# A change to a kernel

A Trainium2 kernel in raw Bass. Each change is traced through the code before it is run; then its result is given, and at the end why.

## The inputs

From the reference program:

~~~python
kernel_name = 'mk_conv_preact_d1_conv_nhwc512_f459be'
_drawn_inputs = setup_inputs
def setup_inputs(seed: int = 0):
    np.random.seed(seed)
    _w = jnp.asarray
    def _rec_inputs():
        import jax
        import jax.numpy as jnp
        _gk = jax.random.key(seed)
        x = -0.000125 + 0.9999 * jax.random.normal(jax.random.fold_in(_gk, 1), (16, 64, 64, 512), jnp.float32)
        return x
    x = _rec_inputs()
    def _L0_conv_setup():
        import jax, jax.numpy as jnp
        import numpy as np
        B, H, W, C = (16, 64, 64, 512)
        C2 = C // 2
        LN_EPS = 0.001
        key = jax.random.key(seed)
        ks = jax.random.split(key, 8)
        s = 0.02
        return {'x': jax.random.normal(ks[0], (B, H, W, C), dtype=jnp.float32), 'ch_wv_w': jax.random.normal(ks[1], (C, C2), dtype=jnp.float32) * s, 'ch_wv_b': jnp.zeros((C2,), jnp.float32), 'ch_wq_w': jax.random.normal(ks[2], (C, 1), dtype=jnp.float32) * s, 'ch_wq_b': jnp.zeros((1,), jnp.float32), 'ch_wz_w': jax.random.normal(ks[3], (C2, C), dtype=jnp.float32) * s, 'ch_wz_b': jnp.zeros((C,), jnp.float32), 'ln_gamma': jnp.ones((C,), jnp.float32), 'ln_beta': jnp.zeros((C,), jnp.float32), 'sp_wv_w': jax.random.normal(ks[4], (C, C2), dtype=jnp.float32) * s, 'sp_wv_b': jnp.zeros((C2,), jnp.float32), 'sp_wq_w': jax.random.normal(ks[5], (C, C2), dtype=jnp.float32) * s, 'sp_wq_b': jnp.zeros((C2,), jnp.float32)}
    _L0_conv_all = _L0_conv_setup()
    _L0_conv_in = {k: v for k, v in _L0_conv_all.items() if k in ('ch_wv_w', 'ch_wv_b', 'ch_wq_w', 'ch_wq_b', 'ch_wz_w', 'ch_wz_b', 'ln_gamma', 'ln_beta', 'sp_wv_w', 'sp_wv_b', 'sp_wq_w', 'sp_wq_b', )}
    del _L0_conv_all
    return {
        "x": x,
        "L0_conv_ch_wv_w": _L0_conv_in["ch_wv_w"],
        "L0_conv_ch_wv_b": _L0_conv_in["ch_wv_b"],
        "L0_conv_ch_wq_w": _L0_conv_in["ch_wq_w"],
        "L0_conv_ch_wq_b": _L0_conv_in["ch_wq_b"],
        "L0_conv_ch_wz_w": _L0_conv_in["ch_wz_w"],
        "L0_conv_ch_wz_b": _L0_conv_in["ch_wz_b"],
        "L0_conv_ln_gamma": _L0_conv_in["ln_gamma"],
        "L0_conv_ln_beta": _L0_conv_in["ln_beta"],
        "L0_conv_sp_wv_w": _L0_conv_in["sp_wv_w"],
        "L0_conv_sp_wv_b": _L0_conv_in["sp_wv_b"],
        "L0_conv_sp_wq_w": _L0_conv_in["sp_wq_w"],
        "L0_conv_sp_wq_b": _L0_conv_in["sp_wq_b"],
    }
def setup_inputs(seed=0):
    import zlib
    import numpy as np
    out = dict(_drawn_inputs(seed))
    spreads = {'L0_conv_ch_wv_b': (0.0, 1.134),
     'L0_conv_ch_wz_b': (0.0, 0.345),
     'L0_conv_ln_gamma': (1.0, 0.6),
     'L0_conv_ln_beta': (0.0, 0.8),
     'L0_conv_sp_wv_b': (0.0, 2.0),
     'L0_conv_sp_wq_b': (0.0, 2.0)}
    factors = {'L0_conv_ch_wv_w': 8.0,
     'L0_conv_ch_wq_w': 8.0,
     'L0_conv_sp_wv_w': 25.089,
     'L0_conv_sp_wq_w': 64.0}
    for name, (base, spread) in spreads.items():
        noise = np.random.default_rng([zlib.crc32(name.encode()), seed]).standard_normal(out[name].shape)
        drawn = base * np.exp(spread * noise) if base else spread * noise
        out[name] = jnp.asarray(drawn.astype(out[name].dtype))
    for name, factor in factors.items():
        out[name] = (out[name] * factor).astype(out[name].dtype)
    return out
~~~

## The kernel

This version passes the check below. Parts that the changes do not touch are left out, as marked.

~~~python
from contextlib import ExitStack
import concourse.bass as bass
from concourse import mybir
F32 = mybir.dt.float32
BF16 = mybir.dt.bfloat16
ALU = mybir.AluOpType
ACT = mybir.ActivationFunctionType
AX = mybir.AxisListType
P = 128
IMAGES, TOKENS, C = 16, 64 * 64, 512
TILES = TOKENS // P
J = C // P
D = C // 2
H = D // P
GROUP = 16
CHUNK = 8
QUAD = 4
QUADS = TILES // QUAD
CHUNKS = TILES // CHUNK
PART = 20
PARTS = (0, PART, TILES)
STRIPS = 4
SW = P // STRIPS
GN_EPS, LN_EPS = 1e-5, 1e-3
EVENTS = (
    "sum_copied", "square_col", "stat_ps", "stat_mean", "stat_group_ps", "stat_group", "stat_group_sb", "stat_m2",
    "stat_var", "rs", "wq_col", "mwq_col", "wq_diag", "wq_row",
    "max_lower", "factor", "mass_ps", "mass_sum", "mass_inv", "part_weight", "pooled_ps", "pooled_n", "pooled",
    "z_ps", "z", "z_sq", "z_var_ps", "z_var", "z_rstd", "z_gamma", "z_beta", "z_exp", "z_den", "cw", "u", "w",
    "y_cent", "y_mean", "q_ps", "q_row", "q_max", "q_exp", "q_inv", "a_ps", "a", "k_ps", "v_col",
    "shift_a", "shift_b", "shift_ps", "shift", "v_diag", "v_row", "u_diag", "u_ps", "u_row", "w_diag", "w_ps",
    "w_row",
)
PART_EVENTS = ("logits_max", "max_t", "max_one", "max_ps", "max_neg", "probs", "weighted_ps", "weighted")
class Image:
    def __init__(self, b, slot, use):
        self.b, self.slot, self.use = b, slot, use
    def at(self, count, n):
        return self.b * count + n
def comes(value):
    return not isinstance(value, int) or value > 0
def image(i, off):
    return Image(i * 2 + off, off % 2, i + off // 2)
def build(nc, x, w, out):
    ctx = ExitStack()
    with ctx:
        def sb(name, shape, dt=F32):
            return ctx.enter_context(nc.sbuf_tensor(name, shape, dt))
        def sem(name):
            return ctx.enter_context(nc.semaphore(name))
# ... lines 51 to 55 left out
        partial = sb("partial", [P, C])
        diag = sb("diag", [P, J, P])
        u_row = sb("u_row", [P, 2, C])
        w_row = sb("w_row", [P, 2, C])
# ... lines 60 to 64 left out
        ident = sb("ident", [P, P])
        ones = sb("ones", [P, P])
        block16 = sb("block16", [P, P])
        sel = sb("sel", [P, 1])
        wq_col = sb("wq_col", [P, J])
        bv_col = sb("bv_col", [P, H])
        bz_col = sb("bz_col", [P, J])
# ... lines 72 to 82 left out
        wqs = sb("wqs", [P, J])
# ... lines 84 to 92 left out
        factor = sb("factor", [P, 2])
        part_weight = sb("part_weight", [P, 2])
        mass_junk = sb("mass_junk", [P, 2])
        mass_sum = sb("mass_sum", [P, 1])
        prob = sb("prob", [P, TILES])
        mass = sb("mass", [P, 2])
        inv_mass = sb("inv_mass", [P, 1])
        pool_n = sb("pool_n", [P, J])
        pool_y = sb("pool_y", [P, J])
        bvz = sb("bvz", [P, J])
        bvz_sum = sb("bvz_sum", [P, 1])
# ... lines 104 to 114 left out
        ucol = sb("ucol", [P, J])
        wcol = sb("wcol", [P, J])
# ... lines 117 to 123 left out
        kcol = sb("kcol", [P, J])
# ... lines 125 to 133 left out
        def bank(name):
            return ctx.enter_context(nc.psum_tensor(name, [P, C], F32))
        gram_ps = bank("gram_ps")
        sum_ps = bank("sum_ps")
        weighted_ps = bank("weighted_ps")
        wq_ps = bank("wq_ps")
        v_ps = bank("v_ps")
        small = bank("small")
        part_ps = (weighted_ps, wq_ps)
        part_sums = (diag[:].rearrange("p j c -> p (j c)"), partial[:])
        gain_ps = [bank("gain0"), bank("gain1")]
        ev = {name: sem(name) for name in EVENTS + PART_EVENTS}
        loaded = [[sem(f"loaded_{s}_{k}") for k in range(QUADS)] for s in range(2)]
        stored = [sem(f"stored_{s}") for s in range(2)]
# ... lines 148 to 157 left out
        made = sem("made")
# ... lines 159 to 163 left out
        gain_done = sem("gain_done")
        scaled = sem("scaled")
        added = sem("added")
        CONSTS = 8
        xv = x.rearrange("b h w c -> b (h w) c").rearrange("b (p t) c -> b p t c", p=P)
        ov = out.rearrange("b h w c -> b (h w) c").rearrange("b (p t) c -> b p t c", p=P)
        wv_t = stage[:, 0, 0:H, :]
        wz = stage[:, 0, H:2 * H, :]
        block = ctx.enter_context(nc.Block())
        def phases(engine, phase):
            phase(None, image(0, 0), image(0, 1))
            with engine.Fori(0, (IMAGES - 2) // 2) as i:
                phase(image(i, 0), image(i, 1), image(i, 2))
                phase(image(i, 1), image(i, 2), image(i, 3))
            last = IMAGES - 1
            phase(image(last // 2, 0), image(last // 2, 1), None)
        LAST = image((IMAGES - 1) // 2, 1)
        @block.sync
        def _(sp):
            def load(img, q):
                tiles = slice(q * QUAD, (q + 1) * QUAD)
                if not (isinstance(img.b, int) and img.b < 2):
                    sp.wait_ge(scaled, img.at(TILES, QUAD * (q + 1) - 2 * TILES))
                sp.dma_start(xs[:, img.slot, tiles, :],
                             xv[bass.ds(img.b, 1), :, tiles, :].rearrange("o p t c -> (o p) t c")
                             ).then_inc(loaded[img.slot][q], 16)
            def store(img, k):
                sp.wait_ge(added, img.at(TILES, (k + 1) * CHUNK))
                sp.dma_start(ov[bass.ds(img.b, 1), :, k * CHUNK:(k + 1) * CHUNK, :].rearrange("o p t c -> (o p) t c"),
                             stage[:, k % 2, :, :]).then_inc(stored[k % 2], 16)
            def phase(prev, cur, nxt):
                def loads(lo, hi):
                    if nxt:
                        for q in range(lo, hi):
                            load(nxt, q)
                def stores(lo, hi):
                    if prev:
                        for k in range(lo, hi):
                            store(prev, k)
                loads(0, 4)
                stores(0, 2)
                loads(4, 6)
                stores(2, 3)
                loads(6, 8)
                stores(3, 4)
# ... lines 209 to 225 left out
        def _(pool):
            nc.gpsimd.memset(ident[:], 0.0).then_inc(made, 1)
            nc.gpsimd.memset(ones[:], 1.0).then_inc(made, 1)
            nc.gpsimd.memset(block16[:], 1.0 / GROUP).then_inc(made, 1)
            nc.gpsimd.memset(sel[:], 1.0 / (SW * TOKENS)).then_inc(made, 1)
            nc.gpsimd.memset(neg_row[:], -1.0).then_inc(made, 1)
            nc.gpsimd.memset(halves[:], -0.5).then_inc(made, 1)
            pool.wait_ge(made, 6)
            nc.gpsimd.affine_select(out=ident[:], in_=ident[:], compare_op=ALU.not_equal, fill=1.0, base=0,
                                    pattern=[[-1, P]], channel_multiplier=1).then_inc(made, 1)
            blocks = block16[:].rearrange("p (g e) -> p g e", e=GROUP)
            nc.gpsimd.affine_select(out=blocks, in_=blocks, compare_op=ALU.is_ge, fill=0.0, base=0,
                                    pattern=[[-GROUP, P // GROUP], [0, GROUP]], channel_multiplier=1
                                    ).then_inc(made, 1)
            pool.wait_ge(made, CONSTS)
            nc.gpsimd.affine_select(out=blocks, in_=blocks, compare_op=ALU.is_ge, fill=0.0, base=GROUP - 1,
                                    pattern=[[GROUP, P // GROUP], [0, GROUP]], channel_multiplier=-1
                                    ).then_inc(made, 1)
            def add(img, lo, hi):
                for t in range(lo, hi):
                    pool.wait_ge(scaled, img.at(TILES, t + 1))
                    pool.wait_ge(gain_done, img.at(TILES, t + 1))
                    dst = stage[:, t // CHUNK % 2, t % CHUNK, :]
                    nc.gpsimd.tensor_tensor(dst, dst, shiftb[:, t % 4, :], ALU.add).then_inc(added, 1)
            def group_power(img):
                pool.wait_ge(ev["stat_var"], img.b + 1)
                nc.gpsimd.tensor_tensor(rs[:, img.slot, :], var[:], halves[:], ALU.pow).then_inc(ev["rs"], 1)
            def layer_power(img):
                pool.wait_ge(ev["z_var"], img.b + 1)
                nc.gpsimd.tensor_tensor(zrstd[:], zvar[:], halves[:, 0:1], ALU.pow).then_inc(ev["z_rstd"], 1)
            def phase(prev, cur, nxt):
                if prev:
                    add(prev, 8, 21)
                layer_power(cur)
                if prev:
                    add(prev, 21, 32)
                add(cur, 0, 5)
                if nxt:
                    group_power(nxt)
                add(cur, 5, 8)
# ... lines 266 to 269 left out
        def _(act):
            def gains(img, lo, hi):
                for t in range(lo, hi):
                    s = gate[:, img.slot, t:t + 1]
                    if t % CHUNK == 0:
                        act.wait_ge(gate_done, img.at(CHUNKS, t // CHUNK + 1))
                    if comes(img.at(TILES, t - 3)):
                        act.wait_ge(added, img.at(TILES, t - 3))
                    nc.scalar.activation(shiftb[:, t % 4, :], w_row[:, img.slot, :], ACT.Copy, scale=s)
                    if comes(img.at(TILES, t - 1)):
                        act.wait_ge(scaled, img.at(TILES, t - 1))
                    nc.scalar.activation(gain_ps[t % 2][:], u_row[:, img.slot, :], ACT.Identity, scale=s,
                                         bias=1.0).then_inc(gain_done, 1)
            def probs(cur, h):
                act.wait_ge(ev["max_neg"], cur.at(2, h + 1))
                c = slice(PARTS[h], PARTS[h + 1])
                nc.scalar.activation(prob[:, c], logit[:, c], ACT.Exp, bias=neg_max[:, h:h + 1],
                                     accum_out=mass[:, h:h + 1]).then_inc(ev["probs"], 1)
            def sums_out(cur, h):
                act.wait_ge(ev["weighted_ps"], cur.at(2, h + 1))
                nc.scalar.activation(part_sums[h], part_ps[h][:], ACT.Copy).then_inc(ev["weighted"], 1)
            def gate_exps(img, k):
                act.wait_ge(t_dotted, img.at(TILES, (k + 1) * CHUNK))
                c = slice(k * CHUNK, (k + 1) * CHUNK)
                nc.scalar.activation(texp[:, c], tdot[:, c], ACT.Exp, scale=-1.0, bias=shift[:]
                                     ).then_inc(gate_exp, 1)
            def stats(img):
                act.wait_ge(ev["stat_ps"], img.b + 1)
                nc.scalar.activation(partial[:], sum_ps[:], ACT.Copy).then_inc(ev["sum_copied"], 1)
            def phase(prev, cur, nxt):
                if prev:
                    gate_exps(prev, 2)
                    gains(prev, 8, 18)
                probs(cur, 0)
                sums_out(cur, 0)
                probs(cur, 1)
                act.wait_ge(ev["max_lower"], cur.b + 1)
                nc.scalar.activation(factor[:], neg_max[:], ACT.Exp, scale=-1.0, bias=neg_all[:]
                                     ).then_inc(ev["factor"], 1)
                if prev:
                    gains(prev, 18, 20)
                sums_out(cur, 1)
                if prev:
                    gains(prev, 20, 22)
                    gate_exps(prev, 3)
                    gains(prev, 22, 25)
                act.wait_ge(ev["z_beta"], cur.b + 1)
                nc.scalar.activation(zexp[:], zbet[:], ACT.Exp, scale=-1.0).then_inc(ev["z_exp"], 1)
                if prev:
                    gains(prev, 25, 27)
                act.wait_ge(ev["q_max"], cur.b + 1)
                nc.scalar.activation(qrow[:], qrow[:], ACT.Exp, bias=qmax[:], accum_out=asum[:]
                                     ).then_inc(ev["q_exp"], 1)
                act.wait_ge(ev["u_ps"], cur.b + 1)
                nc.scalar.activation(u_row[:, cur.slot, :], weighted_ps[:], ACT.Copy).then_inc(ev["u_row"], 1)
                if prev:
                    gains(prev, 27, 28)
                act.wait_ge(ev["w_ps"], cur.b + 1)
                nc.scalar.activation(w_row[:, cur.slot, :], weighted_ps[:], ACT.Copy).then_inc(ev["w_row"], 1)
                if prev:
                    gains(prev, 28, 32)
                act.wait_ge(ev["shift"], cur.b + 1)
                gate_exps(cur, 0)
                gains(cur, 0, 2)
                gate_exps(cur, 1)
                gains(cur, 2, 5)
                if nxt:
                    stats(nxt)
                gains(cur, 5, 8)
# ... lines 339 to 345 left out
        def _(pe):
            pe.wait_ge(made, CONSTS + 1)
            def gram(img, lo, hi):
                for t in range(lo, hi):
                    if t % QUAD == 0:
                        pe.wait_ge(loaded[img.slot][t // QUAD], img.use * 16 + 16)
                    if t == 0:
                        if comes(img.at(1, 0)):
                            pe.wait_ge(ev["square_col"], img.at(1, 0))
                        if comes(img.at(1, 0)):
                            pe.wait_ge(ev["sum_copied"], img.at(1, 0))
                    tile = xs[:, img.slot, t, :]
                    s = (t % STRIPS) * SW
                    nc.tensor.matmul(sum_ps[s:s + SW, :], ones[:, 0:SW], tile, start=t < STRIPS,
                                     stop=t >= TILES - STRIPS)
                    for j in range(J):
                        cols = slice(j * P, (j + 1) * P)
                        last = nc.tensor.matmul(gram_ps[:, cols], tile[:, cols], tile[:, cols],
                                                start=t == 0 and j == 0, stop=t == TILES - 1 and j == J - 1,
                                                skip_group_check=True)
                    if t == TILES - 1:
                        last.then_inc(ev["stat_ps"], 1)
            def row(dst, column_diag):
                return nc.tensor.matmul(dst[:], ones[:], column_diag[:].rearrange("p j c -> p (j c)"),
                                        start=True, stop=True)
            def stats(img):
                pe.wait_ge(ev["sum_copied"], img.b + 1)
                for j in range(J):
                    last = nc.tensor.matmul(small[:, j:j + 1], partial[:, j * P:(j + 1) * P], sel[:, 0:1],
                                            start=True, stop=True)
                last.then_inc(ev["stat_group_ps"], 1)
                pe.wait_ge(ev["stat_mean"], img.b + 1)
                pe.wait_ge(ev["square_col"], img.b + 1)
                nc.tensor.matmul(small[:, 8:8 + 2 * J], block16[:], stat[:, img.slot, :], start=True,
                                        stop=True).then_inc(ev["stat_group"], 1)
                pe.wait_ge(ev["mwq_col"], img.b + 1)
                nc.tensor.matmul(small[:, 16:17], ones[:], mwq_sum[:], start=True, stop=True)
                pe.wait_ge(ev["wq_diag"], img.b + 1)
                row(wq_ps, diag).then_inc(ev["wq_row"], 1)
            def softmax(cur, h):
                pe.wait_ge(ev["logits_max"], cur.at(2, h + 1))
                nc.tensor.transpose(small[0:1, P:2 * P], lmax[:, h:h + 1], ident[:]).then_inc(ev["max_t"], 1)
                pe.wait_ge(ev["max_one"], cur.at(2, h + 1))
                nc.tensor.matmul(small[:, 60:61], neg_row[:], one_max[:], start=True, stop=True
                                 ).then_inc(ev["max_ps"], 1)
                pe.wait_ge(ev["probs"], cur.at(2, h + 1))
                if h == 1:
                    nc.tensor.matmul(small[:, 62:64], ones[:], mass[:], start=True, stop=True
                                     ).then_inc(ev["mass_ps"], 1)
                lo, hi = PARTS[h], PARTS[h + 1]
                for t in range(lo, hi):
                    s = (t % STRIPS) * SW
                    last = nc.tensor.matmul(part_ps[h][s:s + SW, :], prob[:, t:t + 1].to_broadcast([P, SW]),
                                            xs[:, cur.slot, t, :], start=t < lo + STRIPS, stop=t >= hi - STRIPS)
                last.then_inc(ev["weighted_ps"], 1)
            def columns(dst, weight, rhs, blocks, depth):
                for o in range(blocks):
                    for i in range(depth):
                        last = nc.tensor.matmul(dst[:, o:o + 1], weight[:, i, o * P:(o + 1) * P], rhs[:, i:i + 1],
                                                start=i == 0, stop=i == depth - 1)
                return last
            def channel(cur, fill):
                fill(14, 15)
                pe.wait_ge(ev["weighted"], cur.at(2, 2))
                pe.wait_ge(ev["part_weight"], cur.b + 1)
                for j in range(J):
                    for h in range(2):
                        last = nc.tensor.matmul(small[:, 20 + j:21 + j], part_sums[h][:, j * P:(j + 1) * P],
                                                part_weight[:, h:h + 1], start=h == 0, stop=h == 1)
                last.then_inc(ev["pooled_ps"], 1)
                fill(15, 16)
                pe.wait_ge(ev["pooled"], cur.b + 1)
                columns(small[:, 28:28 + J], wvz, pool_y, J, J).then_inc(ev["z_ps"], 1)
                pe.wait_ge(ev["z_sq"], cur.b + 1)
                nc.tensor.matmul(small[:, 36:37], ones[:], zsq[:], start=True, stop=True
                                 ).then_inc(ev["z_var_ps"], 1)
                fill(16, 17)
            def spatial(cur, fill):
                pe.wait_ge(ev["y_mean"], cur.b + 1)
                for j in range(J):
                    last = nc.tensor.matmul(small[0:1, D:2 * D], ymean[:, j:j + 1], wq2[:, j, :], start=j == 0,
                                            stop=j == J - 1)
                last.then_inc(ev["q_ps"], 1)
                pe.wait_ge(ev["u_diag"], cur.b + 1)
                row(weighted_ps, diag).then_inc(ev["u_ps"], 1)
                fill(17, 18)
                pe.wait_ge(ev["q_inv"], cur.b + 1)
                for h in range(H):
                    last = nc.tensor.matmul(small[:, 40 + h:41 + h], qrow[:, h * P:(h + 1) * P], ainv[:],
                                            start=True, stop=True)
                last.then_inc(ev["a_ps"], 1)
                pe.wait_ge(ev["w_diag"], cur.b + 1)
                pe.wait_ge(ev["u_row"], cur.b + 1)
                row(weighted_ps, diag).then_inc(ev["w_ps"], 1)
                pe.wait_ge(ev["a"], cur.b + 1)
                columns(small[:, 44:44 + J], wv2t, acol, J, H).then_inc(ev["k_ps"], 1)
                fill(18, 19)
                pe.wait_ge(ev["v_diag"], cur.b + 1)
                row(v_ps, diag).then_inc(ev["v_row"], 1)
                pe.wait_ge(ev["shift_b"], cur.b + 1)
                nc.tensor.matmul(small[:, 48:49], ones[:], vm_ab[:], start=True, stop=True
                                 ).then_inc(ev["shift_ps"], 1)
            def phase(prev, cur, nxt):
                def fill(lo, hi):
                    if nxt:
                        gram(nxt, lo, hi)
                fill(0, 14)
                softmax(cur, 0)
                softmax(cur, 1)
                channel(cur, fill)
                spatial(cur, fill)
                fill(19, TILES)
                if nxt:
                    stats(nxt)
            gram(image(0, 0), 0, TILES)
# ... lines 461 to 463 left out
            for j in range(J):
                if j >= 2:
                    pe.wait_ge(product, j - 1)
                for h in range(H):
                    last = nc.tensor.matmul(gain_ps[j % 2][:], wv_t[:, h, j * P:(j + 1) * P], wz[:, h, :],
                                            start=h == 0, stop=h == H - 1)
                last.then_inc(product_ps, 1)
            columns(small[:, 52:52 + J], wz, bv_col, J, H).then_inc(bias_ps, 1)
            pe.wait_ge(bias, 2)
# ... lines 473 to 476 left out
        def _(dve):
# ... lines 478 to 489 left out
            def q_dots(img, lo, hi):
                dots(img, lo, hi, wq_ps, qdot, q_junk, q_dotted)
            def gate_dots(img, lo, hi):
                dots(img, lo, hi, v_ps, tdot, t_junk, t_dotted)
            def gates(img, k):
                c = slice(k * CHUNK, (k + 1) * CHUNK)
                dve.wait_ge(gate_exp, img.at(CHUNKS, k + 1))
                v.tensor_scalar(tden[:, c], texp[:, c], 1.0, None, ALU.add).then_inc(gate_den, 1)
                dve.wait_ge(gate_den, img.at(CHUNKS, k + 1))
                v.reciprocal(gate[:, img.slot, c], tden[:, c]).then_inc(gate_done, 1)
            def scale(img, lo, hi):
                for t in range(lo, hi):
# ... lines 502 to 506 left out
                    v.tensor_tensor(stage[:, k % 2, r, :], xs[:, img.slot, t, :], gain_ps[t % 2][:],
                                    ALU.mult).then_inc(scaled, 1)
            def part_max(img, h):
                c = slice(PARTS[h], PARTS[h + 1])
                dve.wait_ge(q_dotted, img.at(TILES, PARTS[h + 1]))
                v.tensor_scalar(logit[:, c], qdot[:, c], small[:, 16:17], None, ALU.add, ALU.max,
                                accum_out=lmax[:, h:h + 1]).then_inc(ev["logits_max"], 1)
                dve.wait_ge(ev["logits_max"], img.at(2, h + 1))
            def whole_max(img, h):
                dve.wait_ge(ev["max_t"], img.at(2, h + 1))
                v.tensor_reduce(one_max[:], small[0:1, P:2 * P], AX.X, ALU.max).then_inc(ev["max_one"], 1)
            def lower_max(img, h):
                dve.wait_ge(ev["max_ps"], img.at(2, h + 1))
                v.tensor_copy(neg_max[:, h:h + 1], small[:, 60:61]).then_inc(ev["max_neg"], 1)
            def diagonal(column, img, name):
                ins = v.tensor_tensor(diag[:], ident[:].unsqueeze(1).to_broadcast([P, J, P]),
                                      column.unsqueeze(2).to_broadcast([P, J, P]), ALU.mult)
                ins.then_inc(ev[name], 1)
            def stats(img, cur):
                def fill(dot, tile):
                    if cur:
                        gate_dots(cur, dot[0], dot[1])
                        scale(cur, tile[0], tile[1])
                dve.wait_ge(ev["stat_ps"], img.b + 1)
                for j in range(J):
                    last = v.tensor_tensor_reduce(out=diag[:, j, :],
                                                  in0=gram_ps[:, j * P:(j + 1) * P], in1=ident[:],
                                                  scale=1.0 / TOKENS, scalar=0.0, op0=ALU.mult, op1=ALU.add,
                                                  accum_out=stat[:, img.slot, J + j:J + j + 1])
                last.then_inc(ev["square_col"], 1)
                dve.wait_ge(ev["square_col"], img.b + 1)
                fill((19, 20), (4, 5))
                dve.wait_ge(ev["stat_group_ps"], img.b + 1)
                v.tensor_copy(stat[:, img.slot, 0:J], small[:, 0:J]).then_inc(ev["stat_mean"], 1)
                fill((20, 21), (5, 5))
                dve.wait_ge(ev["stat_group"], img.b + 1)
                g = gstat[:, img.slot, :]
                v.tensor_copy(g, small[:, 8:8 + 2 * J]).then_inc(ev["stat_group_sb"], 1)
                dve.wait_ge(ev["stat_group_sb"], img.b + 1)
                v.tensor_tensor(m2[:], g[:, 0:J], g[:, 0:J], ALU.mult).then_inc(ev["stat_m2"], 1)
                dve.wait_ge(ev["stat_m2"], img.b + 1)
                v.scalar_tensor_tensor(out=var[:], in0=g[:, J:2 * J], scalar=GN_EPS, in1=m2[:], op0=ALU.add,
                                            op1=ALU.subtract).then_inc(ev["stat_var"], 1)
                dve.wait_ge(ev["stat_var"], img.b + 1)
                fill((21, 22), (5, 6))
                dve.wait_ge(ev["rs"], img.b + 1)
                v.tensor_tensor(wqs[:], wq_col[:], rs[:, img.slot, :], ALU.mult).then_inc(ev["wq_col"], 1)
                dve.wait_ge(ev["wq_col"], img.b + 1)
                diagonal(wqs[:], img, "wq_diag")
                v.tensor_tensor_reduce(out=mwq[:], in0=g[:, 0:J], in1=wqs[:], scale=-1.0, scalar=bq_part[:],
                                       op0=ALU.mult, op1=ALU.add, accum_out=mwq_sum[:]
                                       ).then_inc(ev["mwq_col"], 1)
                fill((22, 24), (6, 8))
            def phase(prev, cur, nxt):
                def fill_prev(lo, hi):
                    if prev:
                        scale(prev, lo, hi)
                def dots_prev(lo, hi):
                    if prev:
                        gate_dots(prev, lo, hi)
                m = gstat[:, cur.slot, 0:J]
                r = rs[:, cur.slot, :]
                dve.wait_ge(ev["wq_row"], cur.b + 1)
                q_dots(cur, 0, 1)
                if prev:
# ... lines 572 to 589 left out
                v.tensor_tensor(neg_all[:], neg_max[:, 0:1], neg_max[:, 1:2], ALU.min
                                ).then_inc(ev["max_lower"], 1)
                dots_prev(26, 27)
                fill_prev(17, 18)
                dve.wait_ge(ev["factor"], cur.b + 1)
                dve.wait_ge(ev["mass_ps"], cur.b + 1)
                v.tensor_tensor_reduce(out=mass_junk[:], in0=small[:, 62:64], in1=factor[:], scale=1.0, scalar=0.0,
                                       op0=ALU.mult, op1=ALU.add, accum_out=mass_sum[:]
                                       ).then_inc(ev["mass_sum"], 1)
                dots_prev(27, 28)
                dve.wait_ge(ev["mass_sum"], cur.b + 1)
                v.reciprocal(inv_mass[:], mass_sum[:]).then_inc(ev["mass_inv"], 1)
                fill_prev(18, 19)
                dve.wait_ge(ev["mass_inv"], cur.b + 1)
                v.tensor_scalar(part_weight[:], factor[:], inv_mass[:], 1.0 / SW, ALU.mult, ALU.mult
                                ).then_inc(ev["part_weight"], 1)
                dots_prev(28, 29)
                fill_prev(19, 20)
                dve.wait_ge(ev["pooled_ps"], cur.b + 1)
                v.tensor_tensor(pool_n[:], small[:, 20:20 + J], m, ALU.subtract).then_inc(ev["pooled_n"], 1)
                dve.wait_ge(ev["pooled_n"], cur.b + 1)
                v.tensor_tensor(pool_y[:], pool_n[:], r, ALU.mult).then_inc(ev["pooled"], 1)
                v.tensor_tensor(ycent[:], stat[:, cur.slot, 0:J], m, ALU.subtract).then_inc(ev["y_cent"], 1)
                dots_prev(29, 30)
                fill_prev(20, 21)
                dots_prev(30, 32)
                dve.wait_ge(ev["z_ps"], cur.b + 1)
                v.tensor_tensor(zcent[:], small[:, 28:28 + J], bvz[:], ALU.add).then_inc(ev["z"], 1)
                dve.wait_ge(ev["z"], cur.b + 1)
                v.tensor_tensor_reduce(out=zjunk[:], in0=zcent[:], in1=zcent[:], scale=1.0 / C, scalar=0.0,
                                       op0=ALU.mult, op1=ALU.add, accum_out=zsq[:]).then_inc(ev["z_sq"], 1)
                v.tensor_tensor(zgam[:], zcent[:], gamma[:], ALU.mult).then_inc(ev["z_gamma"], 1)
                fill_prev(21, 22)
                dve.wait_ge(ev["z_var_ps"], cur.b + 1)
                v.tensor_scalar(zvar[:], small[:, 36:37], LN_EPS, None, ALU.add).then_inc(ev["z_var"], 1)
                if prev:
                    gates(prev, 3)
                fill_prev(22, 23)
                dve.wait_ge(ev["z_gamma"], cur.b + 1)
                dve.wait_ge(ev["z_rstd"], cur.b + 1)
                v.scalar_tensor_tensor(out=zbet[:], in0=zgam[:], scalar=zrstd[:], in1=beta[:], op0=ALU.mult,
                                       op1=ALU.add).then_inc(ev["z_beta"], 1)
                dve.wait_ge(ev["z_exp"], cur.b + 1)
                v.tensor_scalar(zden[:], zexp[:], 1.0, None, ALU.add).then_inc(ev["z_den"], 1)
                dve.wait_ge(ev["z_den"], cur.b + 1)
                v.reciprocal(cw[:], zden[:]).then_inc(ev["cw"], 1)
                dve.wait_ge(ev["cw"], cur.b + 1)
                v.tensor_tensor(ucol[:], cw[:], r, ALU.mult).then_inc(ev["u"], 1)
                dve.wait_ge(ev["u"], cur.b + 1)
                v.tensor_tensor(ymean[:], ycent[:], ucol[:], ALU.mult).then_inc(ev["y_mean"], 1)
                diagonal(ucol[:], cur, "u_diag")
                v.scalar_tensor_tensor(out=wcol[:], in0=ucol[:], scalar=-1.0, in1=m, op0=ALU.mult,
                                       op1=ALU.mult).then_inc(ev["w"], 1)
                fill_prev(23, 25)
                dve.wait_ge(ev["q_ps"], cur.b + 1)
                v.tensor_tensor(qrow[:], small[0:1, D:2 * D], bq2_row[:], ALU.add).then_inc(ev["q_row"], 1)
                dve.wait_ge(ev["q_row"], cur.b + 1)
                v.tensor_reduce(qmax[:], qrow[:], AX.X, ALU.max, negate=True).then_inc(ev["q_max"], 1)
                fill_prev(25, 26)
                dve.wait_ge(ev["q_exp"], cur.b + 1)
                v.reciprocal(ainv[:], asum[:]).then_inc(ev["q_inv"], 1)
                dve.wait_ge(ev["w"], cur.b + 1)
                dve.wait_ge(ev["u_ps"], cur.b + 1)
                diagonal(wcol[:], cur, "w_diag")
                fill_prev(26, 27)
                dve.wait_ge(ev["a_ps"], cur.b + 1)
                v.tensor_copy(acol[:], small[:, 40:40 + H]).then_inc(ev["a"], 1)
                dve.wait_ge(ev["a"], cur.b + 1)
                fill_prev(27, 29)
                dve.wait_ge(ev["k_ps"], cur.b + 1)
                v.tensor_tensor(kcol[:], small[:, 44:44 + J], ucol[:], ALU.mult).then_inc(ev["v_col"], 1)
                dve.wait_ge(ev["v_col"], cur.b + 1)
                dve.wait_ge(ev["w_ps"], cur.b + 1)
                diagonal(kcol[:], cur, "v_diag")
                v.tensor_tensor_reduce(out=terms[:], in0=kcol[:], in1=m, scale=1.0, scalar=0.0, op0=ALU.mult,
                                       op1=ALU.add, accum_out=vm[:]).then_inc(ev["shift_a"], 1)
                dve.wait_ge(ev["shift_a"], cur.b + 1)
                v.tensor_tensor_reduce(out=terms[:, 0:H], in0=acol[:], in1=bv2_col[:], scale=-1.0, scalar=vm[:],
                                       op0=ALU.mult, op1=ALU.add, accum_out=vm_ab[:]
                                       ).then_inc(ev["shift_b"], 1)
                fill_prev(29, 30)
                dve.wait_ge(ev["shift_ps"], cur.b + 1)
                v.tensor_copy(shift[:], small[:, 48:49]).then_inc(ev["shift"], 1)
                dve.wait_ge(ev["v_row"], cur.b + 1)
                for n in range(2):
                    gate_dots(cur, 2 * n, 2 * n + 2)
                    fill_prev(30 + n, 31 + n)
                gate_dots(cur, 4, 12)
                gates(cur, 0)
                gate_dots(cur, 12, 16)
# ... lines 680 to 718 left out
def kernel(**inputs):
# ... lines 720 to 731 left out
    w = {name: nc.dram_tensor(name, a.shape, mybir.dt.from_np(a.dtype), kind="ExternalInput").ap()
         for name, a in arrays.items()}
    out = nc.dram_tensor("out", arrays["x"].shape, F32, kind="ExternalOutput").ap()
# ... lines 735 to 737 left out
~~~

## The check

Each version is built for the chip and then run in the instruction-level simulator with its race detector on. The run must end, and the outputs must be finite and agree with the reference within bounds. A version can fail by a data race, a semaphore race, a deadlock, NaN or inf, wrong values, a read of memory that it has not written, or a refusal by the build. The simulator fills memory that was never written with NaN and refuses most reads of bytes that still belong to an earlier tile.

## Change 1, to the kernel above

~~~diff
--- before.py
+++ after.py
@@ -25,13 +25,13 @@
 EVENTS = (
     "sum_copied", "square_col", "stat_ps", "stat_mean", "stat_group_ps", "stat_group", "stat_group_sb", "stat_m2",
     "stat_var", "rs", "wq_col", "mwq_col", "wq_diag", "wq_row",
-    "max_lower", "factor", "mass_ps", "mass_sum", "mass_inv", "part_weight", "pooled_ps", "pooled_n", "pooled",
+    "max_lower", "factor", "mass_ps", "mass_sum", "mass_inv", "part_weight", "pooled_a", "pooled_n", "pooled",
     "z_ps", "z", "z_sq", "z_var_ps", "z_var", "z_rstd", "z_gamma", "z_beta", "z_exp", "z_den", "cw", "u", "w",
     "y_cent", "y_mean", "q_ps", "q_row", "q_max", "q_exp", "q_inv", "a_ps", "a", "k_ps", "v_col",
     "shift_a", "shift_b", "shift_ps", "shift", "v_diag", "v_row", "u_diag", "u_ps", "u_row", "w_diag", "w_ps",
     "w_row",
 )
-PART_EVENTS = ("logits_max", "max_t", "max_one", "max_ps", "max_neg", "probs", "weighted_ps", "weighted")
+PART_EVENTS = ("logits_max", "max_t", "max_one", "max_ps", "max_neg", "probs", "weighted_ps", "weighted", "pooled_ps")
 class Image:
     def __init__(self, b, slot, use):
         self.b, self.slot, self.use = b, slot, use
@@ -65,7 +65,7 @@
         ident = sb("ident", [P, P])
         ones = sb("ones", [P, P])
         block16 = sb("block16", [P, P])
-        sel = sb("sel", [P, 1])
+        sel = sb("sel", [P, 2])
         wq_col = sb("wq_col", [P, J])
         bv_col = sb("bv_col", [P, H])
         bz_col = sb("bz_col", [P, J])
@@ -97,6 +97,7 @@
         prob = sb("prob", [P, TILES])
         mass = sb("mass", [P, 2])
         inv_mass = sb("inv_mass", [P, 1])
+        pool_a = sb("pool_a", [P, J])
         pool_n = sb("pool_n", [P, J])
         pool_y = sb("pool_y", [P, J])
         bvz = sb("bvz", [P, J])
@@ -141,6 +142,7 @@
         small = bank("small")
         part_ps = (weighted_ps, wq_ps)
         part_sums = (diag[:].rearrange("p j c -> p (j c)"), partial[:])
+        w_diag = partial[:].rearrange("p (j c) -> p j c", c=P)
         gain_ps = [bank("gain0"), bank("gain1")]
         ev = {name: sem(name) for name in EVENTS + PART_EVENTS}
         loaded = [[sem(f"loaded_{s}_{k}") for k in range(QUADS)] for s in range(2)]
@@ -164,7 +166,7 @@
         gain_done = sem("gain_done")
         scaled = sem("scaled")
         added = sem("added")
-        CONSTS = 8
+        CONSTS = 9
         xv = x.rearrange("b h w c -> b (h w) c").rearrange("b (p t) c -> b p t c", p=P)
         ov = out.rearrange("b h w c -> b (h w) c").rearrange("b (p t) c -> b p t c", p=P)
         wv_t = stage[:, 0, 0:H, :]
@@ -227,10 +229,11 @@
             nc.gpsimd.memset(ident[:], 0.0).then_inc(made, 1)
             nc.gpsimd.memset(ones[:], 1.0).then_inc(made, 1)
             nc.gpsimd.memset(block16[:], 1.0 / GROUP).then_inc(made, 1)
-            nc.gpsimd.memset(sel[:], 1.0 / (SW * TOKENS)).then_inc(made, 1)
+            nc.gpsimd.memset(sel[:, 0:1], 1.0 / (SW * TOKENS)).then_inc(made, 1)
+            nc.gpsimd.memset(sel[:, 1:2], 1.0 / SW).then_inc(made, 1)
             nc.gpsimd.memset(neg_row[:], -1.0).then_inc(made, 1)
             nc.gpsimd.memset(halves[:], -0.5).then_inc(made, 1)
-            pool.wait_ge(made, 6)
+            pool.wait_ge(made, 7)
             nc.gpsimd.affine_select(out=ident[:], in_=ident[:], compare_op=ALU.not_equal, fill=1.0, base=0,
                                     pattern=[[-1, P]], channel_multiplier=1).then_inc(made, 1)
             blocks = block16[:].rearrange("p (g e) -> p g e", e=GROUP)
@@ -255,10 +258,10 @@
                 nc.gpsimd.tensor_tensor(zrstd[:], zvar[:], halves[:, 0:1], ALU.pow).then_inc(ev["z_rstd"], 1)
             def phase(prev, cur, nxt):
                 if prev:
-                    add(prev, 8, 21)
+                    add(prev, 8, 23)
                 layer_power(cur)
                 if prev:
-                    add(prev, 21, 32)
+                    add(prev, 23, 32)
                 add(cur, 0, 5)
                 if nxt:
                     group_power(nxt)
@@ -310,24 +313,26 @@
                     gains(prev, 18, 20)
                 sums_out(cur, 1)
                 if prev:
-                    gains(prev, 20, 22)
+                    gains(prev, 20, 24)
                     gate_exps(prev, 3)
-                    gains(prev, 22, 25)
+                    gains(prev, 24, 26)
                 act.wait_ge(ev["z_beta"], cur.b + 1)
                 nc.scalar.activation(zexp[:], zbet[:], ACT.Exp, scale=-1.0).then_inc(ev["z_exp"], 1)
                 if prev:
-                    gains(prev, 25, 27)
+                    gains(prev, 26, 28)
                 act.wait_ge(ev["q_max"], cur.b + 1)
                 nc.scalar.activation(qrow[:], qrow[:], ACT.Exp, bias=qmax[:], accum_out=asum[:]
                                      ).then_inc(ev["q_exp"], 1)
+                if prev:
+                    gains(prev, 28, 29)
                 act.wait_ge(ev["u_ps"], cur.b + 1)
                 nc.scalar.activation(u_row[:, cur.slot, :], weighted_ps[:], ACT.Copy).then_inc(ev["u_row"], 1)
                 if prev:
-                    gains(prev, 27, 28)
+                    gains(prev, 29, 30)
                 act.wait_ge(ev["w_ps"], cur.b + 1)
-                nc.scalar.activation(w_row[:, cur.slot, :], weighted_ps[:], ACT.Copy).then_inc(ev["w_row"], 1)
-                if prev:
-                    gains(prev, 28, 32)
+                nc.scalar.activation(w_row[:, cur.slot, :], wq_ps[:], ACT.Copy).then_inc(ev["w_row"], 1)
+                if prev:
+                    gains(prev, 30, 32)
                 act.wait_ge(ev["shift"], cur.b + 1)
                 gate_exps(cur, 0)
                 gains(cur, 0, 2)
@@ -366,8 +371,14 @@
                     if t == TILES - 1:
                         last.then_inc(ev["stat_ps"], 1)
             def row(dst, column_diag):
-                return nc.tensor.matmul(dst[:], ones[:], column_diag[:].rearrange("p j c -> p (j c)"),
+                return nc.tensor.matmul(dst[:], ones[:], column_diag.rearrange("p j c -> p (j c)"),
                                         start=True, stop=True)
+            def pool_part(cur, h):
+                pe.wait_ge(ev["weighted"], cur.at(2, h + 1))
+                for j in range(J):
+                    last = nc.tensor.matmul(small[:, 64 + 4 * h + j:65 + 4 * h + j],
+                                            part_sums[h][:, j * P:(j + 1) * P], sel[:, 1:2], start=True, stop=True)
+                last.then_inc(ev["pooled_ps"], 1)
             def stats(img):
                 pe.wait_ge(ev["sum_copied"], img.b + 1)
                 for j in range(J):
@@ -381,13 +392,15 @@
                 pe.wait_ge(ev["mwq_col"], img.b + 1)
                 nc.tensor.matmul(small[:, 16:17], ones[:], mwq_sum[:], start=True, stop=True)
                 pe.wait_ge(ev["wq_diag"], img.b + 1)
-                row(wq_ps, diag).then_inc(ev["wq_row"], 1)
+                row(wq_ps, diag[:]).then_inc(ev["wq_row"], 1)
             def softmax(cur, h):
                 pe.wait_ge(ev["logits_max"], cur.at(2, h + 1))
                 nc.tensor.transpose(small[0:1, P:2 * P], lmax[:, h:h + 1], ident[:]).then_inc(ev["max_t"], 1)
                 pe.wait_ge(ev["max_one"], cur.at(2, h + 1))
                 nc.tensor.matmul(small[:, 60:61], neg_row[:], one_max[:], start=True, stop=True
                                  ).then_inc(ev["max_ps"], 1)
+                if h == 1:
+                    pool_part(cur, 0)
                 pe.wait_ge(ev["probs"], cur.at(2, h + 1))
                 if h == 1:
                     nc.tensor.matmul(small[:, 62:64], ones[:], mass[:], start=True, stop=True
@@ -406,13 +419,7 @@
                 return last
             def channel(cur, fill):
                 fill(14, 15)
-                pe.wait_ge(ev["weighted"], cur.at(2, 2))
-                pe.wait_ge(ev["part_weight"], cur.b + 1)
-                for j in range(J):
-                    for h in range(2):
-                        last = nc.tensor.matmul(small[:, 20 + j:21 + j], part_sums[h][:, j * P:(j + 1) * P],
-                                                part_weight[:, h:h + 1], start=h == 0, stop=h == 1)
-                last.then_inc(ev["pooled_ps"], 1)
+                pool_part(cur, 1)
                 fill(15, 16)
                 pe.wait_ge(ev["pooled"], cur.b + 1)
                 columns(small[:, 28:28 + J], wvz, pool_y, J, J).then_inc(ev["z_ps"], 1)
@@ -427,21 +434,19 @@
                                             stop=j == J - 1)
                 last.then_inc(ev["q_ps"], 1)
                 pe.wait_ge(ev["u_diag"], cur.b + 1)
-                row(weighted_ps, diag).then_inc(ev["u_ps"], 1)
-                fill(17, 18)
+                row(weighted_ps, diag[:]).then_inc(ev["u_ps"], 1)
+                pe.wait_ge(ev["w_diag"], cur.b + 1)
+                row(wq_ps, w_diag).then_inc(ev["w_ps"], 1)
                 pe.wait_ge(ev["q_inv"], cur.b + 1)
                 for h in range(H):
                     last = nc.tensor.matmul(small[:, 40 + h:41 + h], qrow[:, h * P:(h + 1) * P], ainv[:],
                                             start=True, stop=True)
                 last.then_inc(ev["a_ps"], 1)
-                pe.wait_ge(ev["w_diag"], cur.b + 1)
-                pe.wait_ge(ev["u_row"], cur.b + 1)
-                row(weighted_ps, diag).then_inc(ev["w_ps"], 1)
                 pe.wait_ge(ev["a"], cur.b + 1)
                 columns(small[:, 44:44 + J], wv2t, acol, J, H).then_inc(ev["k_ps"], 1)
-                fill(18, 19)
+                fill(17, 18)
                 pe.wait_ge(ev["v_diag"], cur.b + 1)
-                row(v_ps, diag).then_inc(ev["v_row"], 1)
+                row(v_ps, diag[:]).then_inc(ev["v_row"], 1)
                 pe.wait_ge(ev["shift_b"], cur.b + 1)
                 nc.tensor.matmul(small[:, 48:49], ones[:], vm_ab[:], start=True, stop=True
                                  ).then_inc(ev["shift_ps"], 1)
@@ -454,7 +459,7 @@
                 softmax(cur, 1)
                 channel(cur, fill)
                 spatial(cur, fill)
-                fill(19, TILES)
+                fill(18, TILES)
                 if nxt:
                     stats(nxt)
             gram(image(0, 0), 0, TILES)
@@ -518,8 +523,8 @@
             def lower_max(img, h):
                 dve.wait_ge(ev["max_ps"], img.at(2, h + 1))
                 v.tensor_copy(neg_max[:, h:h + 1], small[:, 60:61]).then_inc(ev["max_neg"], 1)
-            def diagonal(column, img, name):
-                ins = v.tensor_tensor(diag[:], ident[:].unsqueeze(1).to_broadcast([P, J, P]),
+            def diagonal(dst, column, name):
+                ins = v.tensor_tensor(dst, ident[:].unsqueeze(1).to_broadcast([P, J, P]),
                                       column.unsqueeze(2).to_broadcast([P, J, P]), ALU.mult)
                 ins.then_inc(ev[name], 1)
             def stats(img, cur):
@@ -552,7 +557,7 @@
                 dve.wait_ge(ev["rs"], img.b + 1)
                 v.tensor_tensor(wqs[:], wq_col[:], rs[:, img.slot, :], ALU.mult).then_inc(ev["wq_col"], 1)
                 dve.wait_ge(ev["wq_col"], img.b + 1)
-                diagonal(wqs[:], img, "wq_diag")
+                diagonal(diag[:], wqs[:], "wq_diag")
                 v.tensor_tensor_reduce(out=mwq[:], in0=g[:, 0:J], in1=wqs[:], scale=-1.0, scalar=bq_part[:],
                                        op0=ALU.mult, op1=ALU.add, accum_out=mwq_sum[:]
                                        ).then_inc(ev["mwq_col"], 1)
@@ -601,34 +606,43 @@
                 v.reciprocal(inv_mass[:], mass_sum[:]).then_inc(ev["mass_inv"], 1)
                 fill_prev(18, 19)
                 dve.wait_ge(ev["mass_inv"], cur.b + 1)
-                v.tensor_scalar(part_weight[:], factor[:], inv_mass[:], 1.0 / SW, ALU.mult, ALU.mult
+                v.tensor_scalar(part_weight[:], factor[:], inv_mass[:], None, ALU.mult
                                 ).then_inc(ev["part_weight"], 1)
                 dots_prev(28, 29)
+                dve.wait_ge(ev["part_weight"], cur.b + 1)
+                dve.wait_ge(ev["pooled_ps"], cur.at(2, 1))
+                v.scalar_tensor_tensor(out=pool_a[:], in0=small[:, 64:64 + J], scalar=part_weight[:, 0:1], in1=m,
+                                       op0=ALU.mult, op1=ALU.subtract).then_inc(ev["pooled_a"], 1)
                 fill_prev(19, 20)
-                dve.wait_ge(ev["pooled_ps"], cur.b + 1)
-                v.tensor_tensor(pool_n[:], small[:, 20:20 + J], m, ALU.subtract).then_inc(ev["pooled_n"], 1)
+                dve.wait_ge(ev["pooled_ps"], cur.at(2, 2))
+                dve.wait_ge(ev["pooled_a"], cur.b + 1)
+                v.scalar_tensor_tensor(out=pool_n[:], in0=small[:, 68:68 + J], scalar=part_weight[:, 1:2],
+                                       in1=pool_a[:], op0=ALU.mult, op1=ALU.add).then_inc(ev["pooled_n"], 1)
                 dve.wait_ge(ev["pooled_n"], cur.b + 1)
                 v.tensor_tensor(pool_y[:], pool_n[:], r, ALU.mult).then_inc(ev["pooled"], 1)
                 v.tensor_tensor(ycent[:], stat[:, cur.slot, 0:J], m, ALU.subtract).then_inc(ev["y_cent"], 1)
                 dots_prev(29, 30)
                 fill_prev(20, 21)
-                dots_prev(30, 32)
+                dots_prev(30, 31)
+                fill_prev(21, 22)
+                dots_prev(31, 32)
+                fill_prev(22, 23)
                 dve.wait_ge(ev["z_ps"], cur.b + 1)
                 v.tensor_tensor(zcent[:], small[:, 28:28 + J], bvz[:], ALU.add).then_inc(ev["z"], 1)
                 dve.wait_ge(ev["z"], cur.b + 1)
                 v.tensor_tensor_reduce(out=zjunk[:], in0=zcent[:], in1=zcent[:], scale=1.0 / C, scalar=0.0,
                                        op0=ALU.mult, op1=ALU.add, accum_out=zsq[:]).then_inc(ev["z_sq"], 1)
                 v.tensor_tensor(zgam[:], zcent[:], gamma[:], ALU.mult).then_inc(ev["z_gamma"], 1)
-                fill_prev(21, 22)
                 dve.wait_ge(ev["z_var_ps"], cur.b + 1)
                 v.tensor_scalar(zvar[:], small[:, 36:37], LN_EPS, None, ALU.add).then_inc(ev["z_var"], 1)
                 if prev:
                     gates(prev, 3)
-                fill_prev(22, 23)
+                fill_prev(23, 24)
                 dve.wait_ge(ev["z_gamma"], cur.b + 1)
                 dve.wait_ge(ev["z_rstd"], cur.b + 1)
                 v.scalar_tensor_tensor(out=zbet[:], in0=zgam[:], scalar=zrstd[:], in1=beta[:], op0=ALU.mult,
                                        op1=ALU.add).then_inc(ev["z_beta"], 1)
+                fill_prev(24, 25)
                 dve.wait_ge(ev["z_exp"], cur.b + 1)
                 v.tensor_scalar(zden[:], zexp[:], 1.0, None, ALU.add).then_inc(ev["z_den"], 1)
                 dve.wait_ge(ev["z_den"], cur.b + 1)
@@ -637,43 +651,40 @@
                 v.tensor_tensor(ucol[:], cw[:], r, ALU.mult).then_inc(ev["u"], 1)
                 dve.wait_ge(ev["u"], cur.b + 1)
                 v.tensor_tensor(ymean[:], ycent[:], ucol[:], ALU.mult).then_inc(ev["y_mean"], 1)
-                diagonal(ucol[:], cur, "u_diag")
+                diagonal(diag[:], ucol[:], "u_diag")
                 v.scalar_tensor_tensor(out=wcol[:], in0=ucol[:], scalar=-1.0, in1=m, op0=ALU.mult,
                                        op1=ALU.mult).then_inc(ev["w"], 1)
-                fill_prev(23, 25)
+                fill_prev(25, 26)
+                dve.wait_ge(ev["w"], cur.b + 1)
+                diagonal(w_diag, wcol[:], "w_diag")
                 dve.wait_ge(ev["q_ps"], cur.b + 1)
                 v.tensor_tensor(qrow[:], small[0:1, D:2 * D], bq2_row[:], ALU.add).then_inc(ev["q_row"], 1)
                 dve.wait_ge(ev["q_row"], cur.b + 1)
                 v.tensor_reduce(qmax[:], qrow[:], AX.X, ALU.max, negate=True).then_inc(ev["q_max"], 1)
-                fill_prev(25, 26)
+                fill_prev(26, 27)
                 dve.wait_ge(ev["q_exp"], cur.b + 1)
                 v.reciprocal(ainv[:], asum[:]).then_inc(ev["q_inv"], 1)
-                dve.wait_ge(ev["w"], cur.b + 1)
-                dve.wait_ge(ev["u_ps"], cur.b + 1)
-                diagonal(wcol[:], cur, "w_diag")
-                fill_prev(26, 27)
+                fill_prev(27, 28)
                 dve.wait_ge(ev["a_ps"], cur.b + 1)
                 v.tensor_copy(acol[:], small[:, 40:40 + H]).then_inc(ev["a"], 1)
                 dve.wait_ge(ev["a"], cur.b + 1)
-                fill_prev(27, 29)
+                fill_prev(28, 30)
                 dve.wait_ge(ev["k_ps"], cur.b + 1)
                 v.tensor_tensor(kcol[:], small[:, 44:44 + J], ucol[:], ALU.mult).then_inc(ev["v_col"], 1)
                 dve.wait_ge(ev["v_col"], cur.b + 1)
-                dve.wait_ge(ev["w_ps"], cur.b + 1)
-                diagonal(kcol[:], cur, "v_diag")
+                dve.wait_ge(ev["u_ps"], cur.b + 1)
+                diagonal(diag[:], kcol[:], "v_diag")
                 v.tensor_tensor_reduce(out=terms[:], in0=kcol[:], in1=m, scale=1.0, scalar=0.0, op0=ALU.mult,
                                        op1=ALU.add, accum_out=vm[:]).then_inc(ev["shift_a"], 1)
                 dve.wait_ge(ev["shift_a"], cur.b + 1)
                 v.tensor_tensor_reduce(out=terms[:, 0:H], in0=acol[:], in1=bv2_col[:], scale=-1.0, scalar=vm[:],
                                        op0=ALU.mult, op1=ALU.add, accum_out=vm_ab[:]
                                        ).then_inc(ev["shift_b"], 1)
-                fill_prev(29, 30)
+                fill_prev(30, 32)
+                dve.wait_ge(ev["v_row"], cur.b + 1)
+                gate_dots(cur, 0, 4)
                 dve.wait_ge(ev["shift_ps"], cur.b + 1)
                 v.tensor_copy(shift[:], small[:, 48:49]).then_inc(ev["shift"], 1)
-                dve.wait_ge(ev["v_row"], cur.b + 1)
-                for n in range(2):
-                    gate_dots(cur, 2 * n, 2 * n + 2)
-                    fill_prev(30 + n, 31 + n)
                 gate_dots(cur, 4, 12)
                 gates(cur, 0)
                 gate_dots(cur, 12, 16)
~~~

### Trace

1. The hunks in order.
- Event tables: `pooled_a` joins EVENTS, and `pooled_ps` becomes a part event counted twice per image.
- `sel` becomes [P, 2]; `pool_a` is new; `w_diag` is a [P, J, P] view of `partial`.
- `CONSTS` is 9; there are two `sel` memsets, and the pool wait becomes 7.
- Pool: the split of `add` moves from 21 to 23.
- ACT: the gains are redistributed, and `w_row` is copied from `wq_ps`.
- PE: `row` takes an AP. `pool_part` writes `small` columns 64:68 and 68:72. Part 0 runs in `softmax(cur, 1)` and part 1 in `channel`. The W row goes to `wq_ps`, and the fills move.
- DVE: `diagonal` takes a destination. The weighting of the pool moves to DVE through `pool_a` and `pool_n`. `w_diag` is written earlier, the scales move, and the `shift` copy follows `gate_dots(cur, 0, 4)`.

2. Constants. The memsets are ident, ones, block16, sel 0, sel 1, neg_row and halves, which makes 7. Two selects make 9, and the third makes 10. PE waits for `CONSTS + 1`, which is 10, so both `sel` columns are ready when `pool_part` reads `sel[:, 1:2]`.

3. Pool arithmetic. The old value was sum_h sums_h · factor_h · inv / SW, minus m. The new `pool_a` is (sums_0/SW) · pw_0 − m, and `pool_n` adds (sums_1/SW) · pw_1. The values agree. Each `scalar_tensor_tensor` has one PSUM tensor input. The waits on `part_weight` and `pooled_a` cover the reads on the same engine.

4. Counts of `pooled_ps`. For image 0 the waits are 1 and 2, for image 7 they are 15 and 16, and for image 15 they are 31 and 32. Only PE increments it, in order, so the counts hold.

5. Is `partial` overwritten too early? ACT writes it in `sums_out(cur, 1)`, PE reads it in `pool_part(cur, 1)`, and DVE waits `ev["pooled_ps"], cur.at(2, 2)` well before `diagonal(w_diag, ...)`. PE reads the diagonal before `w_ps`, and ACT waits `w_ps` before it later writes `partial` in `stats(nxt)`. This closes.

6. Is `diag` safe? Its sums are read by `pool_part(cur, 0)` before `pooled_ps`. `u_diag` comes later on DVE. `v_diag` waits `u_ps`, the last reader. The removed `w_ps` wait is not needed, since W now lives in `partial`.

7. Is `wq_ps` safe? PE waited for `weighted` 2b+2 before overwriting it, which covers ACT's `sums_out` read. ACT reads W after `w_ps`. The next `wq_row` is behind `sum_copied` of the next image, which ACT increments after that copy in its FIFO. The removed `u_row` wait protected `weighted_ps` from W, and W no longer goes there; the next image's writes there follow `probs`, which ACT issues later.

8. Can the new tile order deadlock? `gains` at t needs t−3 adds and t−1 scales.
- ACT gain 23 needs scales through tile 21, and DVE does tiles 21 and 22 before `z_ps`.
- Chunk 3 exps follow gain 23, while DVE `gates(prev, 3)` needs nothing later.
- Gain 25, before `z_exp`, needs scale 23, done before `z_beta`. Pool reaches `layer_power` after add 22, for which gain and scale 22 exist.
- Gain 27, before `q_exp`, needs scale 25, which comes before `q_max`.
- DVE scale 29 needs gain 29, after `u_row`; gain 31 needs scale 29.
- PE tile 16 needs quad 4, whose load needs scale 19; tile 17 is in the same quad.

No cycle appears. The waits inside `scale` and `dots` are partly left out.

9. The moved `shift` copy. `gate_dots(cur, 0, 4)` needs `v_row`, and PE issues `shift_ps` after that without needing a dot. ACT's old reads of `shift` ended before `z_exp`. This closes.

10. Are the columns of `small` free? The used ones are 0:4, 8:17, 28:32, 36, 40:42, 44:49, 52:57, 60, 62:64 and the row regions from 128. Columns 64:72 are disjoint from all of them, and every new group is a single matmul with start and stop, so the values survive. The bank is the remaining question.

11. Who reads the `small` bank while `pool_part` writes it? The Trainium skill on PSUM says that a TensorE write and a VectorE read of one bank and quadrant collide even at disjoint columns, and that ordering must be by bank, not address. All of these accesses cover the same 128 partitions.

12. First place, image 0, h = 1. PE issues the matmul into `small[:, 60:61]` with `max_ps` reaching 2. DVE waits for that and runs `v.tensor_copy(neg_max[:, h:h + 1], small[:, 60:61])`. PE formerly waited for `probs` next, which depends on `max_neg` through ACT. Now `pool_part(cur, 0)` comes first, and its only wait is `pe.wait_ge(ev["weighted"], cur.at(2, h + 1))`, the value 1. That comes from ACT's first `sums_out`, which does not depend on DVE's second copy. Four writes to `small[:, 64:68]` are therefore unordered with the read of column 60. Both sides are released by about the same moment, so an overlap is likely.

13. Second place. PE raises `mass_ps`, and DVE reads `small[:, 62:64]` for `mass_sum`. The old `pe.wait_ge(ev["part_weight"], cur.b + 1)` ordered that read before the pool writes. It is removed, and `pool_part(cur, 1)` waits only for `weighted` 2, which ACT gives after copying `wq_ps`. The writes to columns 68:72 have no order against that read.

14. Third place. `pool_a` reads `small[:, 64:68]` after `pooled_ps` 1, while PE may write 68:72 for part 1. PE waits for nothing that follows `pooled_a`, so this pair is open as well.

15. Does the earlier ordering show the same looseness in `small`? The transpose is followed by `max_one`, the mass by `part_weight`, pooling by `pooled`, Z by `z_sq`, the query row by `q_inv`, A by `a`, and K by `shift_b`. Each read of the bank came before PE's next write to it. The change opens the first gaps among the printed accesses.

16. Weighing. Values, counts, buffer reuse and progress all close. The open point is unordered PE writes and DVE reads in the bank `small`, met first at image 0 between column 60 and columns 64:68, and again at the mass and `pool_a` reads. The forecast is a data race of the bank-conflict kind. The doubt is whether the detector orders by bank or by bytes, since the bytes never overlap.

Verdict before the run: it fails with a data race (chance of passing: 27 in 100).

### Result

The version failed with a data race.

~~~text
PsumBankConflict: PSUM bank conflict (core 0): DVE READ(small) and the earlier PE WRITE(small) both use PSUM bank 5, partitions 0-31, and nothing orders them: the earlier instruction is PE instruction #282 and engine DVE is only synchronized with PE instructions through #278.
Prior Instruction I-2036 :  PE Matmult out=[dt.float32@small_set+67:[[512, 128], [1, 1]]] in=[dt.float32@sel_set+1:[[2, 128], [1, 1]], dt.float32@diag_set+384:[[512, 128], [1, 128]]] start_tensor_calc=True stop_tensor_calc=True tile_size=(128, 128) tile_position=(0, 0)  update:S[pooled_ps]++1
Current Instruction I-3031 : DVE TensorCopy wait:S[max_ps]>=2 out=[dt.float32@neg_max_set+1:[[2, 128], [1, 1]]] in=[dt.float32@small_set+60:[[512, 128], [1, 1]]]  update:S[max_neg]++1
~~~

## Trying a fix

Step 12 found this: the PE write at `small` column 67 and the DVE read of column 60 behind `max_ps` 2 share PSUM bank 5 unordered. Part 0 must follow `probs`; steps 13 and 14 need part 1 behind `pooled_a`, which also follows the mass read.

~~~diff
--- before.py
+++ after.py
@@ -400,8 +400,7 @@
                 nc.tensor.matmul(small[:, 60:61], neg_row[:], one_max[:], start=True, stop=True
                                  ).then_inc(ev["max_ps"], 1)
+                pe.wait_ge(ev["probs"], cur.at(2, h + 1))
                 if h == 1:
                     pool_part(cur, 0)
-                pe.wait_ge(ev["probs"], cur.at(2, h + 1))
-                if h == 1:
                     nc.tensor.matmul(small[:, 62:64], ones[:], mass[:], start=True, stop=True
                                      ).then_inc(ev["mass_ps"], 1)
@@ -420,4 +419,5 @@
             def channel(cur, fill):
                 fill(14, 15)
+                pe.wait_ge(ev["pooled_a"], cur.b + 1)
                 pool_part(cur, 1)
                 fill(15, 16)
~~~

`probs` 2b+2 follows `max_neg` 2b+2, so part 0 starts after the column 60 read and ends before `mass_ps`. `pooled_a` b+1 follows both the mass read and the read of 64:68. It needs only part 0, the mass and scales through tile 18, none of which waits for part 1, so no cycle appears. The remaining risk is a second fault hidden by the first, in the moved tiles or the left-out waits; it looks small. Chance of passing: 88 in 100.

The patched version passed the check.

The run confirms that no bank conflict, deadlock or wrong value is left in the simulator; the patched version was not run on a chip, and neither edit was tested alone. It cures the fault, but part 0 no longer starts before `probs`, and part 1 again starts only after `part_weight`; part 0 still comes before the mass matmul. Part 0 "must follow `probs`" is too strong: a wait for `max_neg` at `cur.at(2, 2)` would do. "It needs only" omits `factor` and the previous image's gate dots through tile 28, whose waits are partly left out.

## Why change 1 failed

PSUM accesses by two engines have to be ordered by bank and partitions, not by bytes, as the Trainium skill's PSUM page states. Before the change, PE's wait for `probs` covered the `neg_max` copy through ACT, and its wait for `part_weight` covered the mass read. No pool sum was read between the two parts. The change put part 0 ahead of the `probs` wait, dropped the `part_weight` wait before part 1, and added a read of the first sums that nothing orders against part 1's writes.

The result on a chip could be harmed: by that page an actual overlap raises `PSUM_COLLISION`, and a colliding reader mostly gets wrong data.

The trace in hindsight. The forecast was right, and step 12 decided it. Its words "Both sides are released by about the same moment, so an overlap is likely" rest on a guess about timing; the missing order alone carries the finding. Step 8 rests partly on the left-out waits in `scale` and `dots`.

The result settles step 16's doubt: the detector goes by bank, not bytes. The faults of steps 13 and 14 also follow from the code, though the message does not name them. In the patched version the one wait for `pooled_a` orders both, since DVE raises it after the mass read and the read of the first sums.

To carry over. When a PSUM access is added, or is moved ahead of a wait, list every read and write by another engine in the same bank and 32-partition quadrant, even at disjoint columns, and check that some chain of waits orders each one against it.
